# A change to a kernel

A Trainium2 kernel in raw Bass. Each change is traced through the code before it is run; then its result is given, and at the end why.

## The inputs

From the reference program:

~~~python
kernel_name = 'mk_cond_resid_d4_seqx_r4_7ab9fc'
~~~

The reference program's inputs, by name, type and shape:

~~~text
x: float32 [4, 512, 512]
cond_2048: float32 [4, 512]
L0_cond_W_ih: float32 [512, 1536]
L0_cond_W_hh: float32 [512, 1536]
L0_cond_b_ih: float32 [1536]
L0_cond_b_hh: float32 [1536]
L1_cond_coupling: float32 [512, 512]
L1_cond_bias: float32 [512]
L2_cond_rms_weight: float32 [512]
L2_cond_Wk: float32 [512, 512]
L2_cond_Wo: float32 [512, 512]
L2_cond_ln_gamma: float32 [512]
L2_cond_ln_beta: float32 [512]
~~~

## The kernel

This version passes the check below. Parts that the changes do not touch are left out, as marked.

~~~python
import math
import concourse.bass as bass
from concourse import mybir
from contextlib import ExitStack
fp32 = mybir.dt.float32
fp16 = mybir.dt.float16
i32 = mybir.dt.int32
ALU = mybir.AluOpType
ACT = mybir.ActivationFunctionType
AX = mybir.AxisListType
B, T, D = 4, 512, 512
P = 128
K = D // P
KB = K * B
G3 = 3 * K
GC = G3 * B
DT, EPS, ALPHA, BETA, CLAMP = 0.01, 0.08, 0.7, 0.8, 20.0
STEP = [DT / 2, DT / 2, DT, DT / 6]
REST = ALPHA / BETA
LINEAR = [-3.0 * (1 + 1 / STEP[0]), -3.0, -3.0, -3.0 - 6 / DT]
BLOCKS, L2_EPS = 8, 1e-6
BLOCK = T // BLOCKS
def recovery_sums():
    def vec(p=0.0, q1=0.0, q2=0.0, q3=0.0, q4=0.0):
        return [p, q1, q2, q3, q4]
    def lin(*terms):
        return [sum(c * v[i] for c, v in terms) for i in range(5)]
    p1 = vec(p=1)
    q = [vec(q1=1), vec(q2=1), vec(q3=1), vec(q4=1)]
    def slope(qs, ps):
        return lin((EPS, qs), (-EPS * BETA, ps))
    d1 = slope(q[0], p1)
    p2 = lin((1, p1), (DT / 2, d1))
    d2 = slope(q[1], p2)
    p3 = lin((1, p1), (DT / 2, d2))
    d3 = slope(q[2], p3)
    p4 = lin((1, p1), (DT, d3))
    d4 = slope(q[3], p4)
    pn = lin((1, p1), (DT / 6, d1), (DT / 3, d2), (DT / 3, d3), (DT / 6, d4))
    return [lin((-1, p2), (2 / DT, q[0])),
            lin((-1, p3), (1 / DT, q[0])),
            lin((-1, p4), (-2 / DT, q[0]), (2 / DT, q[1]), (4 / DT, q[2])),
            pn]
HALVES = 2
HK, HC = K // HALVES, KB // HALVES
GATE_ORDER = list(range(2 * K, 3 * K)) + list(range(0, 2 * K))
GATES_AFTER = [range(0, K), range(K, 2 * K), range(2 * K, G3), range(0)]
CHUNKS = T // P
GROUPS = CHUNKS * G3
def build(nc, x, cond, W_ih, W_hh, b_ih, b_hh, coupling, fhn_bias, rms_w, Wk, Wo, ln_g, ln_b, out):
    ctx = ExitStack()
    with ctx:
        def sb(name, shape, dt=fp32):
            return ctx.enter_context(nc.sbuf_tensor(name, shape, dt))
        def ps(name, shape, dt=fp32):
            return ctx.enter_context(nc.psum_tensor(name, shape, dt))
        def sem(name):
            return ctx.enter_context(nc.semaphore(name))
# ... lines 59 to 67 left out
        NS = KB + 2 * G3 + K
# ... lines 69 to 74 left out
        scale = sb("scale", [P, 3])
        sprod = sb("sprod", [P, 1])
        inv = sb("inv", [P, 2])
        kap = sb("kap", [P, 6])
# ... lines 79 to 87 left out
        qnext = sb("qnext", [P, KB])
        q1 = sb("q1", [P, KB])
        q1plain = sb("q1plain", [P, KB])
        tfull = sb("tfull", [P, KB])
        tpart = sb("tpart", [P, 2, K, 2, B], fp16)
        sq = sb("sq", [P, 4, KB])
        cub = sb("cub", [P, KB])
        qhat = sb("qhat", [P, 4, KB])
        phat = sb("phat", [P, KB])
        x1 = sb("x1", [P, 2, KB])
        uscaled = sb("uscaled", [P, KB])
        uhat = sb("uhat", [P, KB])
        drive0 = sb("drive0", [P, KB])
        pn = sb("pn", [P, KB])
        sums0 = sb("sums0", [P, 4, KB])
        sums = sb("sums", [P, 4, KB])
        term = sb("term", [P, 4, KB])
        coef = sb("coef", [P, 4, 4, KB])
        scol = sb("scol", [P, KB])
        bhat = sb("bhat", [P, KB])
        clampc = sb("clampc", [P, 2])
        clampq = sb("clampq", [P, 3])
        bank = 512
        psum = ps("psum", [P, 8 * bank])
        def triple(first, stride):
            return psum[:, first:first + 3 * stride].rearrange("p (s c) -> p s c", c=stride)
        half = bank // 2
        def in_halves(ap):
            return ap.rearrange("p (a c) -> p a c", a=HALVES)
        COPIES = 4
        def copies_in(ap):
            return ap.rearrange("p a b -> p (a b)").unsqueeze(1).broadcast_to([P, COPIES, 2 * B])
        def copies_out(first, stride, between):
            return psum[:, first:first + 2 * stride].rearrange("p (s c) -> p s c", c=stride)[
                :, :, 0:COPIES * between].rearrange("p s (r c) -> p r s c", c=between)
        stage_base = psum[:, bank:2 * bank].rearrange("p (a c) -> p a c", a=HALVES)[:, :, 0:HC]
        stage3 = [triple(0, half), triple(bank + half, half)]
        stage_out = [copies_out(0, half, KB), copies_out(2 * bank, half, KB)]
        Z_AT, Z_STRIDE = 4 * bank + 112, 400
        hn_base = psum[:, 4 * bank:4 * bank + KB]
# ... lines 128 to 131 left out
        qt = psum[:, 6 * bank:8 * bank].rearrange("p (a c) -> p a c", c=bank)[:, :, 0:HC]
# ... lines 133 to 146 left out
        def take(at, n):
            return space[:, at * D:(at + n) * D]
# ... lines 149 to 160 left out
        NB = B * BLOCKS
# ... lines 162 to 199 left out
        stage_sum = [[sem(f"stage_sum{s}{a}") for a in "ab"] for s in range(4)]
        tanh_ready = [[sem(f"tanh_ready{s}{a}") for a in "ab"] for s in range(4)]
        sq_ready = [sem(f"sq_ready{s}") for s in range(4)]
        qhat_ready = [sem(f"qhat_ready{s}") for s in range(4)]
        cub_ready = [sem(f"cub_ready{s}") for s in range(4)]
        base_ready = [sem(f"base_ready{s}") for s in range(4)]
        term_ready = [sem(f"term_ready{s}") for s in range(4)]
        sums_ready = [sem(f"sums_ready{s}") for s in range(4)]
        q1_ready, q1plain_ready, pn_ready = sem("q1_ready"), sem("q1plain_ready"), sem("pn_ready")
        x1_ready, uscaled_ready, uhat_ready = sem("x1_ready"), sem("uscaled_ready"), sem("uhat_ready")
        phat_ready, psum_p_ready, sums0_ready = sem("phat_ready"), sem("psum_p_ready"), sem("sums0_ready")
        drive0_ready, x2_ready = sem("drive0_ready"), sem("x2_ready")
        out_sem = [sem(f"out_sem{i}") for i in range(2 * K)]
        in_mats, in_rows = sem("in_mats"), sem("in_rows")
# ... lines 214 to 227 left out
        def _(sp):
            def load_x(i):
                sp.dma_start(xrow[:, i % 2, :, :], x[:, i * P:(i + 1) * P, :].rearrange("b p d -> p b d")).then_inc(in_x[i % 2], 16)
# ... lines 231 to 241 left out
            sp.dma_start(grid.rearrange("p b d -> p (b d)"),
                         cond.rearrange("b d -> (b d)").unsqueeze(0).broadcast_to([P, B * D])).then_inc(in_rows, 16)
            for dst, src in ((rms_row, rms_w), (gamma_row, ln_g), (beta_row, ln_b), (query_row, cond[1])):
                sp.dma_start(dst, src.unsqueeze(0).broadcast_to([P, D])).then_inc(in_rows, 16)
            sp.wait_ge(gi_mm, GROUPS)
            sp.dma_start(wk_row, Wk.rearrange("(n p) d -> p n d", p=P)).then_inc(in_mats, 16)
# ... lines 248 to 254 left out
        def _(pool):
            pool.memset(ident[:, :], 0.0).then_inc(ident_raw, 1)
            pool.wait_ge(ident_raw, 1)
            pool.affine_select(out=ident[:, :], in_=ident[:, :], compare_op=ALU.not_equal, fill=1.0, base=0,
                               pattern=[[-1, P]], channel_multiplier=1).then_inc(ident_ready, 1)
            sums_of = recovery_sums()
            for src in range(4):
                for r in range(4):
                    pool.memset(coef[:, src, r, :], sums_of[r][src] * (STEP[3] if src == 1 else 1.0))
            pool.iota(feature[:, :], pattern=[[-P, K]], base=0, channel_multiplier=-1,
                      allow_small_or_imprecise_dtypes=True)
            pool.wait_ge(amax_ready, 3)
            pool.partition_all_reduce(amaxa[:, :], amax[:, :], P, bass.bass_isa.ReduceOp.max).then_inc(amax_all, 1)
            pool.wait_ge(phat_ready, 1)
            def next_drive(v, t_next):
                pool.wait_ge(h_ready, v)
                if t_next >= 2:
                    pool.wait_ge(x2_ready, t_next - 1)
                pool.tensor_tensor(x1[:, t_next % 2, :], xT_all[:, t_next + 1, :, :].rearrange("p k b -> p (k b)"), h[:, :],
                                   ALU.add).then_inc(x1_ready, 1)
                pool.wait_ge(x1_ready, v)
                pool.tensor_tensor(uscaled[:, :], x1[:, t_next % 2, :], scol[:, :], ALU.mult).then_inc(uscaled_ready, 1)
                pool.wait_ge(uscaled_ready, v)
                pool.tensor_tensor(uhat[:, :], uscaled[:, :], bhat[:, :], ALU.add).then_inc(uhat_ready, 1)
            def start_sums(v):
                pool.wait_ge(uhat_ready, v)
                pool.wait_ge(phat_ready, v)
                pool.tensor_tensor(drive0[:, :], uhat[:, :], phat[:, :], ALU.subtract).then_inc(drive0_ready, 1)
                pool.tensor_tensor(sums0[:, :, :], coef[:, 0, :, :],
                                   phat[:, :].unsqueeze(1).broadcast_to([P, 4, KB]), ALU.mult).then_inc(psum_p_ready, 1)
                pool.wait_ge(psum_p_ready, v)
                pool.tensor_tensor(sums0[:, 0:3, :], sums0[:, 0:3, :],
                                   uhat[:, :].unsqueeze(1).broadcast_to([P, 3, KB]), ALU.add).then_inc(sums0_ready, 1)
            def new_x(t):
                pool.wait_ge(q1plain_ready, t + 1)
                pool.tensor_tensor(xT[:, t, :, :].rearrange("p k b -> p (k b)"), x1[:, t % 2, :], q1plain[:, :],
                                   ALU.add).then_inc(x2_ready, 1)
            pool.wait_ge(whh_ready, 1)
            pool.wait_ge(cpl_ready, 1)
            next_drive(1, 0)
            start_sums(1)
            def step(t):
                now, tail = t + 1, t + 2
                pool.wait_ge(q1_ready, now)
                pool.tensor_tensor(term[:, :, :], coef[:, 1, :, :],
                                   q1[:, :].unsqueeze(1).broadcast_to([P, 4, KB]), ALU.mult).then_inc(term_ready[0], 1)
                pool.wait_ge(sums0_ready, now)
                pool.wait_ge(term_ready[0], now)
                pool.tensor_tensor(sums[:, :, :], sums0[:, :, :], term[:, :, :], ALU.add).then_inc(sums_ready[0], 1)
                if t >= 1:
                    new_x(t - 1)
                for s in (1, 2):
                    pool.wait_ge(qhat_ready[s], now)
                    pool.wait_ge(sums_ready[s - 1], now)
                    pool.tensor_tensor(term[:, s:4, :], coef[:, 1 + s, s:4, :],
                                       qhat[:, s, :].unsqueeze(1).broadcast_to([P, 4 - s, KB]),
                                       ALU.mult).then_inc(term_ready[s], 1)
                    pool.wait_ge(term_ready[s], now)
                    pool.tensor_tensor(sums[:, s:4, :], sums[:, s:4, :], term[:, s:4, :],
                                       ALU.add).then_inc(sums_ready[s], 1)
                    if s == 1 and tail <= T:
                        next_drive(tail, now)
                if tail <= T:
                    pool.wait_ge(qhat_ready[3], now)
                    pool.wait_ge(sums_ready[2], now)
                    pool.tensor_tensor(pn[:, :], sums[:, 3, :], qhat[:, 3, :], ALU.add).then_inc(pn_ready, 1)
                    pool.wait_ge(pn_ready, now)
                    pool.tensor_scalar(phat[:, :], pn[:, :], clampc[:, 0:1], clampc[:, 1:2],
                                       ALU.min, ALU.max).then_inc(phat_ready, 1)
                    start_sums(tail)
            for t in range(T):
                step(t)
            new_x(T - 1)
# ... lines 328 to 333 left out
            for b in range(B):
                for n in range(K):
                    e = b * K + n
                    pool.wait_ge(y_ready, e + 1)
                    pool.tensor_tensor(x2s[b % 2][:, n, :], x2s[b % 2][:, n, :], beta_row, ALU.add).then_inc(shifted_ready, 1)
        @block.scalar
        def _(act):
            for src, at, n in ((cond.rearrange("b (k p) -> (b k) p", p=P), 0, KB),
                               (b_ih.rearrange("(n p) -> n p", p=P), KB, G3),
                               (b_hh.rearrange("(n p) -> n p", p=P), KB + G3, G3),
                               (fhn_bias.rearrange("(n p) -> n p", p=P), KB + 2 * G3, K)):
                act.dma_start(small[at:at + n, :], src).then_inc(in_small, 16)
            def turn_x(i):
                for b in range(B):
                    e = i * B + b
                    act.wait_ge(turned, e + 1)
                    act.activation(xT[:, i * P:(i + 1) * P, :, b].rearrange("p t k -> p k t"),
                                   bounce[e % 4].rearrange("p (k t) -> p k t", k=K), ACT.Copy).then_inc(xT_ready, 1)
            def keep_inputs(i, tiles):
                for n in tiles:
                    g = i * G3 + n
                    act.wait_ge(gi_mm, g + 1)
                    act.activation(gi[:, i * P:(i + 1) * P, n, :], gbank[g % 4].rearrange("p (t b) -> p t b", b=B),
                                   ACT.Identity, bias=bias3[:, 2, n:n + 1]).then_inc(gi_ready, 1)
            turn_x(0)
            act.wait_ge(consts_ready, 1)
            for i in range(CHUNKS):
# ... lines 361 to 366 left out
                if i == 0:
                    act.wait_ge(scales_ready, 1)
                    for k in range(K):
                        act.activation(whh[:, 0, k, :], w_row[:, k, :], ACT.Identity, scale=scale[:, 0:1]).then_inc(w_hi, 1)
            act.wait_ge(hn_base_ready, 1)
            k_gate, k_prod, k_half, k_full, k_sixth = [act.alloc_register(f"act_scale{i}") for i in range(5)]
            for n, r in enumerate((k_gate, k_prod, k_half, k_full, k_sixth)):
                act.reg_load(r, kap[0:1, n:n + 1].bitcast(i32))
            k_h = act.alloc_register("act_scale_h")
            act.reg_load(k_h, scale[0:1, 2:3].bitcast(i32))
            k_stage = [k_half, k_half, k_full, k_sixth]
            def gate_input(v, read):
                if read is not None:
                    act.wait_ge(z_sum, read)
                act.activation(rz_base.rearrange("p a (n b) -> p a n b", b=B),
                               gi[:, v - 1, 0:2 * K, :].rearrange("p (a n) b -> p a n b", a=2), ACT.Copy,
                               scale=k_prod).then_inc(gibase_ready, 1)
            def sigmoid_r(v):
                act.wait_ge(nr_sum, v)
                act.activation(rz[:, 0:KB], gates[:, KB:2 * KB], ACT.Sigmoid, scale=k_gate).then_inc(r_ready, 1)
            def sigmoid_z(v):
                act.wait_ge(z_sum, v)
                act.activation(rz[:, KB:2 * KB], gates[:, 2 * KB:3 * KB], ACT.Sigmoid, scale=k_gate).then_inc(z_ready, 1)
            def candidate(v):
                act.wait_ge(narg_ready, v)
                act.activation(cand[:, :], narg[:, :], ACT.Tanh).then_inc(cand_ready, 1)
            def h_high(v, made):
                act.wait_ge(h_ready, made)
                act.activation(hpart[:, :, 0, :], h[:, :].rearrange("p (k b) -> p k b", b=B), ACT.Copy,
                               scale=k_h).then_inc(h_hi, 1)
            for v in (1, 2):
                gate_input(v, v - 1 if v > 1 else None)
# ... lines 399 to 402 left out
            for a in range(HALVES):
                act.activation(tpart[:, 0, a * HK:(a + 1) * HK, 0, :], condT[:, a * HK:(a + 1) * HK, :], ACT.Tanh)
                act.activation(tfull[:, a * HC:(a + 1) * HC], first[:, a * HC:(a + 1) * HC], ACT.Tanh).then_inc(tanh0_ready, 1)
            coef_p = recovery_sums()[3][4]
            def step(t):
                now, tail, gru = t + 1, t + 2, t + 3
                for s in range(4):
                    for a in range(HALVES):
                        act.wait_ge(stage_sum[s][a], now)
                        arg = qt[:, a, :] if s < 3 else qnext[:, a * HC:(a + 1) * HC]
                        act.activation(tpart[:, (s + 1) % 2, a * HK:(a + 1) * HK, 0, :], arg.rearrange("p (k b) -> p k b", b=B),
                                       ACT.Tanh, scale=k_stage[s])
                        act.activation(tfull[:, a * HC:(a + 1) * HC], arg, ACT.Tanh,
                                       scale=k_stage[s]).then_inc(tanh_ready[s][a], 1)
                    if s < 3:
                        act.activation(sq[:, s + 1, :].rearrange("p (a c) -> p a c", a=HALVES), qt, ACT.Square,
                                       scale=k_stage[s]).then_inc(sq_ready[s + 1], 1)
                        act.activation(qhat[:, s + 1, :].rearrange("p (a c) -> p a c", a=HALVES), qt, ACT.Copy,
                                       scale=STEP[s] * (coef_p if s == 2 else 1.0)).then_inc(qhat_ready[s + 1], 1)
                    else:
                        if gru < T:
                            h_high(gru + 1, gru)
                        act.wait_ge(q1_ready, tail)
                        if t >= 1:
                            act.wait_ge(x2_ready, t)
                        act.activation(q1plain[:, :], q1[:, :], ACT.Copy, scale=k_sixth).then_inc(q1plain_ready, 1)
                    if s == 1 and gru <= T:
                        gate_input(gru, tail)
                        sigmoid_r(gru)
                    if s == 2 and gru <= T:
                        candidate(gru)
                        sigmoid_z(gru)
            for t in range(T):
                step(t)
            for k in range(2 * K):
                act.wait_ge(mats_turned, k + 1)
                act.activation(wkT[:, k, :] if k < K else woT[:, k - K, :], bounce[k % 4], ACT.Copy).then_inc(mats_ready, 1)
            def row_out(b, n):
                e = b * K + n
                act.wait_ge(x2_turned, e + 1)
                if b >= 2:
                    act.wait_ge(x3_ready, e - 2 * K + 1)
                act.activation(x2s[b % 2][:, n, :], bounce[e % 2], ACT.Copy).then_inc(x2s_ready, 1)
            for b in range(2):
                for n in range(K):
                    row_out(b, n)
            def distances(b):
                for k in range(K):
                    act.activation(spread[:, b, k, :], grid[:, b, :], ACT.Abs, bias=feature[:, k:k + 1]).then_inc(dist_ready, 1)
            distances(0)
            act.wait_ge(keys_mm, 1)
            act.activation(scratch[0:NB, :], pwork[0][0:NB, :], ACT.Square, accum_out=sumsq[:, :]).then_inc(sumsq_ready, 1)
            act.wait_ge(var_ready, 1)
            act.activation(root[0:NB, 0:1], newton[0:NB, 0, 0:1], ACT.Sqrt).then_inc(root_ready, 1)
            act.wait_ge(sexp_in, 1)
            act.activation(srow[:, 2, :, :], srow[:, 1, :, :], ACT.Exp).then_inc(sexp_ready, 1)
            act.wait_ge(proj_mm, 1)
            act.activation(proj4, pwork[2][0:B, :], ACT.Copy).then_inc(proj4_ready, 1)
            for b in range(B):
                act.wait_ge(projb_mm, b + 1)
                act.activation(projb[:, b, :], bounce[b], ACT.Copy).then_inc(projb_ready, 1)
            def deviation(b):
                act.wait_ge(var_ready, b + 2)
                act.activation(root[:, :], newton[:, 0, :], ACT.Sqrt).then_inc(root_ready, 1)
            def normalize(b, n):
                e = b * K + n
                act.wait_ge(rstd_ready, b + 1)
                if b >= 2:
                    act.wait_ge(out_sem[e % (2 * K)], 16)
                act.activation(normed[:, b % 2, n, :], ytile[:, n, :], ACT.Identity, bias=shift[:, b % 2, n:n + 1],
                               scale=rstd[:, b % 2, n:n + 1]).then_inc(normed_ready, 1)
            deviation(0)
            for n in range(K):
                normalize(0, n)
            distances(1)
            for b in range(B):
                for n in range(K):
                    e = b * K + n
                    act.wait_ge(x3_turned, e + 1)
                    if e >= 2:
                        act.wait_ge(sample_mm, e - 1)
                    act.activation(x3T[:, e % 2, :, :].rearrange("p k t -> p (k t)"), bounce[2 + e % 2], ACT.Copy).then_inc(x3T_ready, 1)
                    if b == 0 and n == 1:
                        deviation(1)
# ... lines 487 to 496 left out
        def _(dve):
            done = [0]
            def link(ins):
                done[0] += 1
                ins.then_inc(linked, 1)
                dve.wait_ge(linked, done[0])
# ... lines 503 to 518 left out
            def powers(lo, hi):
                link(dve.tensor_scalar(amaxa[:, lo:hi], amaxa[:, lo:hi], 2.0 ** -24, None, ALU.max))
                link(dve.tensor_scalar(pow2[:, lo:hi].bitcast(i32), amaxa[:, lo:hi].bitcast(i32), 0x7F800000, None, ALU.bitwise_and))
                link(dve.reciprocal(scale[:, lo:hi], pow2[:, lo:hi]))
                dve.tensor_scalar(scale[:, lo:hi], scale[:, lo:hi], 2.0 ** 14, None, ALU.mult).then_inc(scales_ready, 1)
# ... lines 524 to 563 left out
            def h_high(v):
                dve.tensor_scalar(hpart[:, :, 0, :], h3, s_h, None, ALU.mult).then_inc(h_hi, 1)
            def h_low(v):
                dve.wait_ge(h_hi, v)
                dve.scalar_tensor_tensor(hpart[:, :, 1, :], h3, s_h, hpart[:, :, 0, :],
                                         ALU.mult, ALU.subtract).then_inc(h_parts, 1)
            def sum_nr(v):
                dve.wait_ge(gibase_ready, v)
                dve.wait_ge(nr_mm, v)
                dve.tensor_reduce(gates[:, 0:2 * KB], gate3[0].rearrange("p s c -> p c s")[:, 0:2 * KB, :],
                                  AX.X, ALU.add).then_inc(nr_sum, 1)
            def sum_z(v):
                dve.wait_ge(z_mm, v)
                dve.tensor_reduce(gates[:, 2 * KB:3 * KB], gate3[1].rearrange("p s c -> p c s")[:, 0:KB, :],
                                  AX.X, ALU.add).then_inc(z_sum, 1)
            def reset(v):
                dve.wait_ge(r_ready, v)
                dve.tensor_tensor(gated[:, :], gates[:, 0:KB], rz[:, 0:KB], ALU.mult).then_inc(gated_ready, 1)
            def argument(v):
                dve.wait_ge(gated_ready, v)
                dve.scalar_tensor_tensor(narg[:, :].rearrange("p (k b) -> p k b", b=B),
                                         gated[:, :].rearrange("p (k b) -> p k b", b=B), kap[:, 0:1],
                                         gi[:, v - 1, 2 * K:3 * K, :],
                                         ALU.mult, ALU.add).then_inc(narg_ready, 1)
            def difference(v):
                dve.wait_ge(cand_ready, v)
                dve.tensor_tensor(hdiff[:, :], h[:, :], cand[:, :], ALU.subtract).then_inc(hdiff_ready, 1)
            def weigh(v):
                dve.wait_ge(hdiff_ready, v)
                dve.wait_ge(z_ready, v)
                dve.tensor_tensor(zdiff[:, :], rz[:, KB:2 * KB], hdiff[:, :], ALU.mult).then_inc(zdiff_ready, 1)
            def new_h(v, read=None):
                if read is not None:
                    dve.wait_ge(x1_ready, read)
                dve.wait_ge(zdiff_ready, v)
                dve.tensor_tensor(h[:, :], zdiff[:, :], cand[:, :], ALU.add).then_inc(h_ready, 1)
            dve.wait_ge(in_rows, 80)
            for c1, c2, o1, o2 in ((1.0, 0.5, ALU.add, ALU.mult), (D - 1.0, 0.0, ALU.mult, ALU.max), (D - 1.0, None, ALU.min, None)):
# ... lines 602 to 616 left out
            def split_tanh(s, a, v, ready, n):
                dve.wait_ge(ready, n)
                dve.scalar_tensor_tensor(tpart[:, s % 2, a * HK:(a + 1) * HK, 1, :],
                                         tfull[:, a * HC:(a + 1) * HC].rearrange("p (k b) -> p k b", b=B), 1.0,
                                         tpart[:, s % 2, a * HK:(a + 1) * HK, 0, :], ALU.mult, ALU.subtract).then_inc(t_parts[s][a], 1)
            for a in range(HALVES):
                split_tanh(0, a, 1, tanh0_ready, a + 1)
            def square(v):
                dve.wait_ge(q1_ready, v)
                dve.scalar_tensor_tensor(sq[:, 0, :], q1[:, :], kap[:, 5:6], q1[:, :],
                                         ALU.mult, ALU.mult).then_inc(sq_ready[0], 1)
            def cubic(s, v):
                if s == 0:
                    dve.wait_ge(sq_ready[0], v)
                    dve.scalar_tensor_tensor(cub[:, :], sq[:, 0, :], LINEAR[0], q1[:, :],
                                             ALU.add, ALU.mult).then_inc(cub_ready[0], 1)
                else:
                    dve.wait_ge(qhat_ready[s], v)
                    dve.scalar_tensor_tensor(in_halves(cub[:, :]), in_halves(sq[:, s, :]), LINEAR[s], qt,
                                             ALU.add, ALU.mult).then_inc(cub_ready[s], 1)
            def base(s, v):
                dve.wait_ge(cub_ready[s], v)
                if s == 0:
                    dve.wait_ge(drive0_ready, v)
                    dve.scalar_tensor_tensor(stage_base, in_halves(cub[:, :]), -STEP[3] / 3, in_halves(drive0[:, :]),
                                             ALU.mult, ALU.add).then_inc(base_ready[0], 1)
                else:
                    dve.wait_ge(sums_ready[s - 1], v)
                    dve.scalar_tensor_tensor(stage_base, in_halves(cub[:, :]), -STEP[s - 1] / 3, in_halves(sums[:, s - 1, :]),
                                             ALU.mult, ALU.add).then_inc(base_ready[s], 1)
            def sum_stage(s, a, v):
                dve.wait_ge(base_ready[s], v)
                dve.wait_ge(stage_mm[s][a], v)
                dve.tensor_reduce(qt[:, a, :] if s < 3 else qnext[:, a * HC:(a + 1) * HC],
                                  stage3[a].rearrange("p s c -> p c s")[:, 0:HC, :],
                                  AX.X, ALU.add).then_inc(stage_sum[s][a], 1)
            def clip(v):
                if v > 1:
                    dve.wait_ge(q1plain_ready, v - 1)
                dve.wait_ge(stage_sum[3][1], v)
                dve.tensor_scalar(q1[:, :], qnext[:, :], clampq[:, 0:1], clampq[:, 1:2],
                                  ALU.min, ALU.max).then_inc(q1_ready, 1)
            square(1)
            cubic(0, 1)
            base(0, 1)
            def step(t):
                now, tail, gru = t + 1, t + 2, t + 3
                gated_step = gru <= T
                sum_stage(0, 0, now)
                sum_stage(0, 1, now)
                split_tanh(1, 0, now, tanh_ready[0][0], now)
                split_tanh(1, 1, now, tanh_ready[0][1], now)
                cubic(1, now)
                base(1, now)
                sum_stage(1, 0, now)
                sum_stage(1, 1, now)
                split_tanh(2, 0, now, tanh_ready[1][0], now)
                split_tanh(2, 1, now, tanh_ready[1][1], now)
                cubic(2, now)
                base(2, now)
                if gated_step:
                    sum_nr(gru)
                sum_stage(2, 0, now)
                sum_stage(2, 1, now)
                if gated_step:
                    reset(gru)
                split_tanh(3, 0, now, tanh_ready[2][0], now)
                if gated_step:
                    argument(gru)
                split_tanh(3, 1, now, tanh_ready[2][1], now)
                cubic(3, now)
                if gated_step:
                    difference(gru)
                    sum_z(gru)
                base(3, now)
                sum_stage(3, 0, now)
                if gated_step:
                    weigh(gru)
                sum_stage(3, 1, now)
                if gated_step:
                    new_h(gru)
                if tail <= T:
                    split_tanh(0, 0, tail, tanh_ready[3][0], now)
                clip(now)
                if tail <= T:
                    split_tanh(0, 1, tail, tanh_ready[3][1], now)
                    square(tail)
                    if gru < T:
                        h_low(gru + 1)
                    cubic(0, tail)
                    base(0, tail)
# ... lines 708 to 710 left out
            for n in range(BLOCKS):
                dve.tensor_reduce(blk[:, :, :, n], xT[:, n * BLOCK:(n + 1) * BLOCK, :, :].rearrange("p t k b -> p k b t"),
                                  AX.X, ALU.add).then_inc(blk_ready, 1)
            then = link
            def rsqrt(rows_n, cols, var_done, root_sem, v, out_ap):
                dve.wait_ge(root_sem, v)
                a, r, w = newton[0:rows_n, 0, 0:cols], newton[0:rows_n, 1, 0:cols], newton[0:rows_n, 2, 0:cols]
                then(dve.reciprocal(r, root[0:rows_n, 0:cols]))
                then(dve.tensor_tensor(w, r, r, ALU.mult))
                then(dve.tensor_tensor(w, w, a, ALU.mult))
                then(dve.tensor_scalar(w, w, -0.5, 1.5, ALU.mult, ALU.add))
                then(dve.tensor_tensor(out_ap, r, w, ALU.mult))
# ... lines 723 to 744 left out
            def turn_to_weights(b):
                for k in range(K):
                    e = b * K + k
                    dve.wait_ge(dist_ready, e + 1)
                    dve.tensor_scalar(spread[:, b, k, :], spread[:, b, k, :], 1.0, 1.0, ALU.min, ALU.subtract).then_inc(spread_ready, 1)
# ... lines 750 to 764 left out
            def scale_of(b):
                dve.tensor_scalar(newton[:, 0, :], moments[:, b % 2, :, 1], L2_EPS, None, ALU.add).then_inc(var_ready, 1)
                rsqrt(P, K, None, root_ready, b + 2, rstd[:, b % 2, :])
                dve.scalar_tensor_tensor(shift[:, b % 2, :], moments[:, b % 2, :, 0], -1.0, rstd[:, b % 2, :],
                                         ALU.mult, ALU.mult).then_inc(rstd_ready, 1)
                dve.wait_ge(rstd_ready, b + 1)
            def add_x2(b, n):
                e = b * K + n
                dve.wait_ge(normed_ready, e + 1)
                dve.tensor_tensor(x3[:, b % 2, n, :], normed[:, b % 2, n, :], gamma_row, ALU.mult).then_inc(scaled_ready, 1)
                dve.wait_ge(shifted_ready, e + 1)
                dve.wait_ge(scaled_ready, e + 1)
                dve.tensor_tensor(x3[:, b % 2, n, :], x3[:, b % 2, n, :], x2s[b % 2][:, n, :], ALU.add).then_inc(x3_ready, 1)
# ... lines 778 to 802 left out
        def _(pe):
            pe.wait_ge(ident_ready, 1)
            def turn_x(i):
                pe.wait_ge(in_x[i % 2], 16 * (i // 2 + 1))
                for b in range(B):
                    e = i * B + b
                    if e >= 4:
                        pe.wait_ge(xT_ready, e - 3)
                    for k in range(K):
                        mm = pe.transpose(bounce[e % 4][:, k * P:(k + 1) * P], xrow[:, i % 2, b, k * P:(k + 1) * P],
                                          ident[:, :])
                    mm.then_inc(turned, 1)
# ... lines 815 to 844 left out
            def gates_mm(c):
                n = GATE_ORDER[c]
                part, col, last = (0, c * B, 2 * K - 1) if c < 2 * K else (1, (c - 2 * K) * B, G3 - 1)
                for k in range(K):
                    for w in range(2):
                        mm = pe.matmul(gate_out[part][:, :, :, col:col + B], whh[:, w, k, n * P:(n + 1) * P],
                                       copies_in(hpart[:, k, :, :]), start=(col == 0 and k == 0 and w == 0),
                                       stop=(c == last and k == K - 1 and w == 1), skip_group_check=True)
                if c == 2 * K - 1:
                    mm.then_inc(nr_mm, 1)
                if c == G3 - 1:
                    mm.then_inc(z_mm, 1)
# ... lines 857 to 861 left out
            def stage_products(s, ks, ns):
                for n in ns:
                    a, col = n // HK, n % HK * B
                    for k in ks:
                        for w in range(2):
                            mm = pe.matmul(stage_out[a][:, :, :, col:col + B], cpl[:, w, k, n * P:(n + 1) * P],
                                           copies_in(tpart[:, s % 2, k, :, :]), start=(col == 0 and k == 0 and w == 0),
                                           stop=(n % HK == HK - 1 and k == K - 1 and w == 1), skip_group_check=True)
                return mm
            k_first, k_second = range(HK), range(HK, K)
            def step(now, gru):
                for s in range(4):
                    pe.wait_ge(t_parts[s][0], now)
                    stage_products(s, k_first, range(HK + 1))
                    pe.wait_ge(t_parts[s][1], now)
                    stage_products(s, k_second, range(HK)).then_inc(stage_mm[s][0], 1)
                    stage_products(s, k_first, range(HK + 1, K))
                    stage_products(s, k_second, range(HK, K)).then_inc(stage_mm[s][1], 1)
                    if gru is not None:
                        if s == 0:
                            pe.wait_ge(h_parts, gru)
                        for c in GATES_AFTER[s]:
                            gates_mm(c)
# ... lines 885 to 890 left out
            for k in range(2 * K):
                if k == 0:
                    pe.wait_ge(stage_sum[3][1], T)
                if k >= 4:
                    pe.wait_ge(mats_ready, k - 3)
                for n in range(K):
                    row = wk_row if k < K else wo_row
                    mm = pe.transpose(bounce[k % 4][:, n * P:(n + 1) * P], row[:, n, (k % K) * P:(k % K + 1) * P], ident[:, :])
                mm.then_inc(mats_turned, 1)
            def turn_x2(b, n):
                e = b * K + n
                if e < 2:
                    pe.wait_ge(mats_ready, K + 1 + e)
                else:
                    pe.wait_ge(x2s_ready, e - 1)
                if 2 * K <= e < 2 * K + 2:
                    pe.wait_ge(projb_ready, B)
                for k in range(K):
                    mm = pe.transpose(bounce[e % 2][:, k * P:(k + 1) * P], xT[:, n * P:(n + 1) * P, k, b], ident[:, :])
                mm.then_inc(x2_turned, 1)
# ... lines 911 to 934 left out
            def turn_x3(e):
                b, n = divmod(e, K)
                pe.wait_ge(x3_ready, e + 1)
                if e >= 2:
                    pe.wait_ge(x3T_ready, e - 1)
                for k in range(K):
                    mm = pe.transpose(bounce[2 + e % 2][:, k * P:(k + 1) * P], x3[:, b % 2, n, k * P:(k + 1) * P], ident[:, :])
                mm.then_inc(x3_turned, 1)
# ... lines 943 to 959 left out
_INS = ['x', 'cond_2048', 'L0_cond_W_ih', 'L0_cond_W_hh', 'L0_cond_b_ih', 'L0_cond_b_hh', 'L1_cond_coupling',
        'L1_cond_bias', 'L2_cond_rms_weight', 'L2_cond_Wk', 'L2_cond_Wo', 'L2_cond_ln_gamma', 'L2_cond_ln_beta']
_OUTS = [((B, T, D), 'float32')]
def kernel(**inputs):
# ... lines 964 to 969 left out
    for name in _INS:
        a = _np.ascontiguousarray(inputs[name])
        arrays[f"in_{name}_dram"] = a
        args.append(nc.dram_tensor(f"in_{name}_dram", a.shape, _mybir.dt.from_np(a.dtype), kind="ExternalInput").ap())
    for i, (shape, dtype) in enumerate(_OUTS):
        dt = _mybir.dt.from_np(_np.dtype(dtype))
        args.append(nc.dram_tensor(f"out_{i}_dram", shape, dt, kind="ExternalOutput").ap())
# ... lines 977 to 981 left out
~~~

## The check

Each version is built for the chip and then run in the instruction-level simulator with its race detector on. The run must end, and the outputs must be finite and agree with the reference within bounds. A version can fail by a data race, a semaphore race, a deadlock, NaN or inf, wrong values, a read of memory that it has not written, or a refusal by the build. The simulator fills memory that was never written with NaN and refuses most reads of bytes that still belong to an earlier tile.

## Change 1, to the kernel above

~~~diff
--- before.py
+++ after.py
@@ -91,18 +91,15 @@
         tfull = sb("tfull", [P, KB])
         tpart = sb("tpart", [P, 2, K, 2, B], fp16)
         sq = sb("sq", [P, 4, KB])
-        cub = sb("cub", [P, KB])
-        qhat = sb("qhat", [P, 4, KB])
         phat = sb("phat", [P, KB])
         x1 = sb("x1", [P, 2, KB])
         uscaled = sb("uscaled", [P, KB])
         uhat = sb("uhat", [P, KB])
         drive0 = sb("drive0", [P, KB])
         pn = sb("pn", [P, KB])
-        sums0 = sb("sums0", [P, 4, KB])
+        pterm = sb("pterm", [P, 4, KB])
         sums = sb("sums", [P, 4, KB])
-        term = sb("term", [P, 4, KB])
-        coef = sb("coef", [P, 4, 4, KB])
+        qterm = sb("qterm", [P, 4, 4, KB])
         scol = sb("scol", [P, KB])
         bhat = sb("bhat", [P, KB])
         clampc = sb("clampc", [P, 2])
@@ -121,6 +118,8 @@
             return psum[:, first:first + 2 * stride].rearrange("p (s c) -> p s c", c=stride)[
                 :, :, 0:COPIES * between].rearrange("p s (r c) -> p r s c", c=between)
         stage_base = psum[:, bank:2 * bank].rearrange("p (a c) -> p a c", a=HALVES)[:, :, 0:HC]
+        scratch_at = bank + 2 * HC
+        cub, square0, clipped, lowest = [psum[:, scratch_at + i * KB:scratch_at + (i + 1) * KB] for i in range(4)]
         stage3 = [triple(0, half), triple(bank + half, half)]
         stage_out = [copies_out(0, half, KB), copies_out(2 * bank, half, KB)]
         Z_AT, Z_STRIDE = 4 * bank + 112, 400
@@ -200,14 +199,14 @@
         stage_sum = [[sem(f"stage_sum{s}{a}") for a in "ab"] for s in range(4)]
         tanh_ready = [[sem(f"tanh_ready{s}{a}") for a in "ab"] for s in range(4)]
         sq_ready = [sem(f"sq_ready{s}") for s in range(4)]
-        qhat_ready = [sem(f"qhat_ready{s}") for s in range(4)]
+        qterm_ready = [sem(f"qterm_ready{s}") for s in range(4)]
+        pterm_ready, clipped_ready = sem("pterm_ready"), sem("clipped_ready")
         cub_ready = [sem(f"cub_ready{s}") for s in range(4)]
         base_ready = [sem(f"base_ready{s}") for s in range(4)]
-        term_ready = [sem(f"term_ready{s}") for s in range(4)]
         sums_ready = [sem(f"sums_ready{s}") for s in range(4)]
         q1_ready, q1plain_ready, pn_ready = sem("q1_ready"), sem("q1plain_ready"), sem("pn_ready")
         x1_ready, uscaled_ready, uhat_ready = sem("x1_ready"), sem("uscaled_ready"), sem("uhat_ready")
-        phat_ready, psum_p_ready, sums0_ready = sem("phat_ready"), sem("psum_p_ready"), sem("sums0_ready")
+        phat_ready, sums0_ready = sem("phat_ready"), sem("sums0_ready")
         drive0_ready, x2_ready = sem("drive0_ready"), sem("x2_ready")
         out_sem = [sem(f"out_sem{i}") for i in range(2 * K)]
         in_mats, in_rows = sem("in_mats"), sem("in_rows")
@@ -257,10 +256,6 @@
             pool.wait_ge(ident_raw, 1)
             pool.affine_select(out=ident[:, :], in_=ident[:, :], compare_op=ALU.not_equal, fill=1.0, base=0,
                                pattern=[[-1, P]], channel_multiplier=1).then_inc(ident_ready, 1)
-            sums_of = recovery_sums()
-            for src in range(4):
-                for r in range(4):
-                    pool.memset(coef[:, src, r, :], sums_of[r][src] * (STEP[3] if src == 1 else 1.0))
             pool.iota(feature[:, :], pattern=[[-P, K]], base=0, channel_multiplier=-1,
                       allow_small_or_imprecise_dtypes=True)
             pool.wait_ge(amax_ready, 3)
@@ -272,19 +267,12 @@
                     pool.wait_ge(x2_ready, t_next - 1)
                 pool.tensor_tensor(x1[:, t_next % 2, :], xT_all[:, t_next + 1, :, :].rearrange("p k b -> p (k b)"), h[:, :],
                                    ALU.add).then_inc(x1_ready, 1)
-                pool.wait_ge(x1_ready, v)
-                pool.tensor_tensor(uscaled[:, :], x1[:, t_next % 2, :], scol[:, :], ALU.mult).then_inc(uscaled_ready, 1)
                 pool.wait_ge(uscaled_ready, v)
                 pool.tensor_tensor(uhat[:, :], uscaled[:, :], bhat[:, :], ALU.add).then_inc(uhat_ready, 1)
-            def start_sums(v):
+            def first_drive(v):
                 pool.wait_ge(uhat_ready, v)
                 pool.wait_ge(phat_ready, v)
                 pool.tensor_tensor(drive0[:, :], uhat[:, :], phat[:, :], ALU.subtract).then_inc(drive0_ready, 1)
-                pool.tensor_tensor(sums0[:, :, :], coef[:, 0, :, :],
-                                   phat[:, :].unsqueeze(1).broadcast_to([P, 4, KB]), ALU.mult).then_inc(psum_p_ready, 1)
-                pool.wait_ge(psum_p_ready, v)
-                pool.tensor_tensor(sums0[:, 0:3, :], sums0[:, 0:3, :],
-                                   uhat[:, :].unsqueeze(1).broadcast_to([P, 3, KB]), ALU.add).then_inc(sums0_ready, 1)
             def new_x(t):
                 pool.wait_ge(q1plain_ready, t + 1)
                 pool.tensor_tensor(xT[:, t, :, :].rearrange("p k b -> p (k b)"), x1[:, t % 2, :], q1plain[:, :],
@@ -292,36 +280,32 @@
             pool.wait_ge(whh_ready, 1)
             pool.wait_ge(cpl_ready, 1)
             next_drive(1, 0)
-            start_sums(1)
+            first_drive(1)
             def step(t):
                 now, tail = t + 1, t + 2
-                pool.wait_ge(q1_ready, now)
-                pool.tensor_tensor(term[:, :, :], coef[:, 1, :, :],
-                                   q1[:, :].unsqueeze(1).broadcast_to([P, 4, KB]), ALU.mult).then_inc(term_ready[0], 1)
+                pool.wait_ge(pterm_ready, now)
+                pool.tensor_tensor(pterm[:, 0:3, :], pterm[:, 0:3, :],
+                                   uhat[:, :].unsqueeze(1).broadcast_to([P, 3, KB]), ALU.add).then_inc(sums0_ready, 1)
+                pool.wait_ge(qterm_ready[0], now)
                 pool.wait_ge(sums0_ready, now)
-                pool.wait_ge(term_ready[0], now)
-                pool.tensor_tensor(sums[:, :, :], sums0[:, :, :], term[:, :, :], ALU.add).then_inc(sums_ready[0], 1)
+                pool.tensor_tensor(sums[:, :, :], pterm[:, :, :], qterm[:, 0, :, :], ALU.add).then_inc(sums_ready[0], 1)
                 if t >= 1:
                     new_x(t - 1)
                 for s in (1, 2):
-                    pool.wait_ge(qhat_ready[s], now)
+                    pool.wait_ge(qterm_ready[s], now)
                     pool.wait_ge(sums_ready[s - 1], now)
-                    pool.tensor_tensor(term[:, s:4, :], coef[:, 1 + s, s:4, :],
-                                       qhat[:, s, :].unsqueeze(1).broadcast_to([P, 4 - s, KB]),
-                                       ALU.mult).then_inc(term_ready[s], 1)
-                    pool.wait_ge(term_ready[s], now)
-                    pool.tensor_tensor(sums[:, s:4, :], sums[:, s:4, :], term[:, s:4, :],
+                    pool.tensor_tensor(sums[:, s:4, :], sums[:, s:4, :], qterm[:, s, s:4, :],
                                        ALU.add).then_inc(sums_ready[s], 1)
                     if s == 1 and tail <= T:
                         next_drive(tail, now)
                 if tail <= T:
-                    pool.wait_ge(qhat_ready[3], now)
+                    pool.wait_ge(qterm_ready[3], now)
                     pool.wait_ge(sums_ready[2], now)
-                    pool.tensor_tensor(pn[:, :], sums[:, 3, :], qhat[:, 3, :], ALU.add).then_inc(pn_ready, 1)
+                    pool.tensor_tensor(pn[:, :], sums[:, 3, :], qterm[:, 3, 3, :], ALU.add).then_inc(pn_ready, 1)
                     pool.wait_ge(pn_ready, now)
                     pool.tensor_scalar(phat[:, :], pn[:, :], clampc[:, 0:1], clampc[:, 1:2],
                                        ALU.min, ALU.max).then_inc(phat_ready, 1)
-                    start_sums(tail)
+                    first_drive(tail)
             for t in range(T):
                 step(t)
             new_x(T - 1)
@@ -374,6 +358,8 @@
                 act.reg_load(r, kap[0:1, n:n + 1].bitcast(i32))
             k_h = act.alloc_register("act_scale_h")
             act.reg_load(k_h, scale[0:1, 2:3].bitcast(i32))
+            k_c = act.alloc_register("act_scale_c")
+            act.reg_load(k_c, scale[0:1, 1:2].bitcast(i32))
             k_stage = [k_half, k_half, k_full, k_sixth]
             def gate_input(v, read):
                 if read is not None:
@@ -403,7 +389,25 @@
             for a in range(HALVES):
                 act.activation(tpart[:, 0, a * HK:(a + 1) * HK, 0, :], condT[:, a * HK:(a + 1) * HK, :], ACT.Tanh)
                 act.activation(tfull[:, a * HC:(a + 1) * HC], first[:, a * HC:(a + 1) * HC], ACT.Tanh).then_inc(tanh0_ready, 1)
-            coef_p = recovery_sums()[3][4]
+            sums_of = recovery_sums()
+            def stage_terms(s):
+                for r in range(s + 1, 4):
+                    ins = act.activation(in_halves(qterm[:, s + 1, r, :]), qt, ACT.Copy, scale=STEP[s] * sums_of[r][s + 2])
+                ins.then_inc(qterm_ready[s + 1], 1)
+            def first_terms(v):
+                act.wait_ge(phat_ready, v)
+                for r in range(4):
+                    ins = act.activation(pterm[:, r, :], phat[:, :], ACT.Copy, scale=sums_of[r][0])
+                ins.then_inc(pterm_ready, 1)
+                act.wait_ge(q1_ready, v)
+                for r in range(4):
+                    ins = act.activation(qterm[:, 0, r, :], q1[:, :], ACT.Copy, scale=STEP[3] * sums_of[r][1])
+                ins.then_inc(qterm_ready[0], 1)
+            def scaled_drive(v):
+                act.wait_ge(x1_ready, v)
+                act.activation(uscaled[:, :], x1[:, (v - 1) % 2, :], ACT.Copy, scale=k_c).then_inc(uscaled_ready, 1)
+            first_terms(1)
+            scaled_drive(1)
             def step(t):
                 now, tail, gru = t + 1, t + 2, t + 3
                 for s in range(4):
@@ -414,14 +418,19 @@
                                        ACT.Tanh, scale=k_stage[s])
                         act.activation(tfull[:, a * HC:(a + 1) * HC], arg, ACT.Tanh,
                                        scale=k_stage[s]).then_inc(tanh_ready[s][a], 1)
-                    if s < 3:
-                        act.activation(sq[:, s + 1, :].rearrange("p (a c) -> p a c", a=HALVES), qt, ACT.Square,
+                    if s < 2:
+                        act.activation(in_halves(sq[:, s + 1, :]), qt, ACT.Square,
                                        scale=k_stage[s]).then_inc(sq_ready[s + 1], 1)
-                        act.activation(qhat[:, s + 1, :].rearrange("p (a c) -> p a c", a=HALVES), qt, ACT.Copy,
-                                       scale=STEP[s] * (coef_p if s == 2 else 1.0)).then_inc(qhat_ready[s + 1], 1)
-                    else:
+                        stage_terms(s)
+                    if s == 2:
+                        stage_terms(s)
+                        act.activation(in_halves(sq[:, s + 1, :]), qt, ACT.Square,
+                                       scale=k_stage[s]).then_inc(sq_ready[s + 1], 1)
+                    if s == 3:
                         if gru < T:
                             h_high(gru + 1, gru)
+                        if tail <= T:
+                            first_terms(tail)
                         act.wait_ge(q1_ready, tail)
                         if t >= 1:
                             act.wait_ge(x2_ready, t)
@@ -429,6 +438,8 @@
                     if s == 1 and gru <= T:
                         gate_input(gru, tail)
                         sigmoid_r(gru)
+                    if s == 1 and tail <= T:
+                        scaled_drive(tail)
                     if s == 2 and gru <= T:
                         candidate(gru)
                         sigmoid_z(gru)
@@ -623,26 +634,28 @@
                 split_tanh(0, a, 1, tanh0_ready, a + 1)
             def square(v):
                 dve.wait_ge(q1_ready, v)
-                dve.scalar_tensor_tensor(sq[:, 0, :], q1[:, :], kap[:, 5:6], q1[:, :],
+                dve.wait_ge(clipped_ready, v)
+                dve.scalar_tensor_tensor(square0, q1[:, :], kap[:, 5:6], clipped,
                                          ALU.mult, ALU.mult).then_inc(sq_ready[0], 1)
             def cubic(s, v):
                 if s == 0:
                     dve.wait_ge(sq_ready[0], v)
-                    dve.scalar_tensor_tensor(cub[:, :], sq[:, 0, :], LINEAR[0], q1[:, :],
+                    dve.scalar_tensor_tensor(cub, square0, LINEAR[0], q1[:, :],
                                              ALU.add, ALU.mult).then_inc(cub_ready[0], 1)
                 else:
-                    dve.wait_ge(qhat_ready[s], v)
-                    dve.scalar_tensor_tensor(in_halves(cub[:, :]), in_halves(sq[:, s, :]), LINEAR[s], qt,
+                    dve.wait_ge(sq_ready[s], v)
+                    dve.wait_ge(qterm_ready[s], v)
+                    dve.scalar_tensor_tensor(in_halves(cub), in_halves(sq[:, s, :]), LINEAR[s], qt,
                                              ALU.add, ALU.mult).then_inc(cub_ready[s], 1)
             def base(s, v):
                 dve.wait_ge(cub_ready[s], v)
                 if s == 0:
                     dve.wait_ge(drive0_ready, v)
-                    dve.scalar_tensor_tensor(stage_base, in_halves(cub[:, :]), -STEP[3] / 3, in_halves(drive0[:, :]),
+                    dve.scalar_tensor_tensor(stage_base, in_halves(cub), -STEP[3] / 3, in_halves(drive0[:, :]),
                                              ALU.mult, ALU.add).then_inc(base_ready[0], 1)
                 else:
                     dve.wait_ge(sums_ready[s - 1], v)
-                    dve.scalar_tensor_tensor(stage_base, in_halves(cub[:, :]), -STEP[s - 1] / 3, in_halves(sums[:, s - 1, :]),
+                    dve.scalar_tensor_tensor(stage_base, in_halves(cub), -STEP[s - 1] / 3, in_halves(sums[:, s - 1, :]),
                                              ALU.mult, ALU.add).then_inc(base_ready[s], 1)
             def sum_stage(s, a, v):
                 dve.wait_ge(base_ready[s], v)
@@ -651,11 +664,17 @@
                                   stage3[a].rearrange("p s c -> p c s")[:, 0:HC, :],
                                   AX.X, ALU.add).then_inc(stage_sum[s][a], 1)
             def clip(v):
+                dve.wait_ge(stage_sum[3][1], v)
+                dve.scalar_tensor_tensor(clipped, qnext[:, :], clampq[:, 0:1], lowest,
+                                         ALU.min, ALU.max).then_inc(clipped_ready, 1)
                 if v > 1:
                     dve.wait_ge(q1plain_ready, v - 1)
-                dve.wait_ge(stage_sum[3][1], v)
-                dve.tensor_scalar(q1[:, :], qnext[:, :], clampq[:, 0:1], clampq[:, 1:2],
-                                  ALU.min, ALU.max).then_inc(q1_ready, 1)
+                dve.wait_ge(qterm_ready[0], v)
+                dve.scalar_tensor_tensor(q1[:, :], qnext[:, :], clampq[:, 0:1], lowest,
+                                         ALU.min, ALU.max).then_inc(q1_ready, 1)
+            link(dve.memset(lowest, 1.0))
+            link(dve.tensor_scalar(lowest, lowest, clampq[:, 1:2], None, ALU.mult))
+            dve.tensor_copy(clipped, q1[:, :]).then_inc(clipped_ready, 1)
             square(1)
             cubic(0, 1)
             base(0, 1)
~~~

### Trace

1. Hunks in order.
 - Buffers: SBUF `cub`, `qhat`, `sums0`, `term`, `coef` go. `pterm` [P,4,KB] and `qterm` [P,4,4,KB] come.
 - PSUM: `cub, square0, clipped, lowest` are four KB-wide slices from `scratch_at = bank + 2 * HC`.
 - Semaphores: `qhat_ready`, `term_ready`, `psum_p_ready` go; `qterm_ready`, `pterm_ready`, `clipped_ready` come.
 - Pool: no `coef` memsets and no products; `first_drive` replaces `start_sums`; the `uhat` add into `pterm` opens `step`.
 - ACT: register `k_c`, and `stage_terms`, `first_terms`, `scaled_drive`.
 - DVE: `square`, `cubic`, `base`, `clip` use the PSUM slices; `lowest` and `clipped` are set before `square(1)`.

2. PSUM geometry. KB = 16, HC = 8, bank = 512. `cub` is columns 528..543, `square0` 544..559, `clipped` 560..575, `lowest` 576..591, all in bank 1. `stage_base` uses 512..519 and 768..775, so there is no overlap. `stage_out[0]` writes from columns 0 and 256 (bank 0), and `stage_out[1]` starts at `2 * bank` (bank 2). TensorE therefore stays out of bank 1 during stage products. `stage3` reads columns 512.. and 768.. there, on DVE. Inside the loop the printed stage code makes bank 1 DVE-only.

3. Operand legality. The Trainium skill allows a VectorE instruction at most one tensor input from PSUM. `square`: `q1` SBUF, `clipped` PSUM. `cubic(0)`: `square0` PSUM, `q1` SBUF. `cubic(s)`: `sq` SBUF, `qt` PSUM. `base`: `cub` PSUM with `sums` or `drive0` in SBUF. `clip`: `qnext` SBUF, `lowest` PSUM. One each, fp32 writes throughout. No Pool instruction names a PSUM slice.

4. Are the coefficients the same? The old stage-s term used `coef[:, 1 + s, s:4]`, that is `sums_of[r][1+s]`, times `qt * STEP[s-1]`. New `stage_terms(0)` writes `qterm[:, 1, 1..3]` with `STEP[0] * sums_of[r][2]`; `stage_terms(2)` writes only `qterm[:, 3, 3]` with `STEP[2] * sums_of[3][4]`. Pool reads `qterm[:, s, s:4, :]` and `qterm[:, 3, 3, :]`, all written. `pterm` uses source 0 and `qterm[:, 0]` uses `STEP[3] * sums_of[r][1]`. They match. Whether `k_c` (`scale[0:1, 1:2]`) equals `scol` depends on lines left out.

5. Does `first_terms` deadlock? Step t=0, ACT s=3: `phat_ready >= 2` needs Pool's `pn`, which needs `qterm_ready[3] >= 1`, set at s=2. `q1_ready >= 2` needs `clip(1)`, which waits `stage_sum[3][1] >= 1` and `qterm_ready[0] >= 1`, set by `first_terms(1)`. `split_tanh(0, 0, 2, ...)` before it needs `tanh_ready[3][0]`, incremented earlier in ACT's s=3. No cycle. At t=T-1, `tail <= T` is false, so `first_terms` is skipped; `clip(T)` needs `qterm_ready[0] >= T`, supplied at t=T-2.

6. Does `scaled_drive(tail)` block? It waits `x1_ready >= tail` at s=1. Pool reaches that add after `qterm_ready[1]` and `new_x(t-1)`, which needs `q1plain_ready >= t`, set in the previous ACT step. `h_ready >= tail` came from step t-1. Pool then waits `uscaled_ready`, which ACT supplies. ACT's preceding `sigmoid_r(gru)` needs `sum_nr` after `base(2)`, whose `sums_ready[1]` Pool increments before `next_drive`. In the prologue, `x1_ready` 1 needs nothing from `uscaled`. The queues advance.

7. Overwrites in the loop. `pterm` and `qterm[:, 0]` are rewritten after `phat_ready >= tail`, which Pool increments after reading both. `phat` is rewritten after Pool waited `pterm_ready >= now`. `qt` is overwritten by the next `sum_stage` after `cubic` waited both `sq_ready[s]` and `qterm_ready[s]`, covering both ACT orders. `q1` is overwritten after `q1plain_ready >= v-1` and `qterm_ready[0] >= v`; Pool no longer reads it. `uhat` is rewritten after `sums0_ready` of the step. `sums` at the next step waits `qterm_ready[0]`, downstream of `q1_ready` and thus of `base(3)`.

8. First reads. `lowest`: memset and multiply, each under `link`. `tensor_copy(clipped, q1)` has no direct `q1_ready` wait. The initial `q1` write is in left-out lines; if it is an earlier DVE instruction, the two completed links that follow it on a strict FIFO queue put it behind. `square(1)` waits `clipped_ready >= 1`. These counts agree.

9. The end of the loop. Bank 1 now has DVE accesses after the last stage sum, which it did not have before. `clip(T)` does, after `stage_sum[3][1] >= T`: write `clipped` with `lowest` as input, then `q1` with `lowest` again. Formerly `clip` touched only SBUF. On PE the matrix turns begin with `if k == 0: pe.wait_ge(stage_sum[3][1], T)` and then transpose into `bounce[k % 4][:, n * P:(n + 1) * P]`, n = 0..3, a full 512-column bank per k. Is anything between that wait and k=1 tied to `clip(T)`? `pe.wait_ge(mats_ready, k - 3)` starts at k=4. `q1_ready` and `clipped_ready` appear in no printed PE wait. So PE and `clip(T)` leave the same semaphore value and run side by side.

10. Is a `bounce` slice bank 1? Its definition is left out. Each `bounce` fills a whole bank, and there are four of them. `gbank`, also indexed modulo 4, is filled from the same input phase, which suggests the two take the eight banks four apiece. The `k == 0` wait is on the last reader of `stage3[1]`, columns 768.. onward in banks 1 and 2, which is the wait needed if `bounce` covers banks 0 to 3. A placement in banks 4 to 7 is not excluded, since `qt` in 6 and 7 also has last reads before that sum. The wait favours banks 0 to 3 without proving it.

11. If bank 1 is `bounce[1]`, the k=1 transposes write columns 512..1023 while `clipped` is written at 560..575 and `lowest` read at 576..591, in the same bank and quadrants. The Trainium skill states that TensorE writing and VectorE reading or writing one bank × quadrant at once is a collision, to be guarded with a semaphore. The four k=0 transposes that come first only delay PE; they are no order against DVE. A timing in which `clip(T)` finishes first would still leave the pair unordered.

12. Weighing. In-loop dataflow, operands and waits hold on the printed lines. The exposed place is the reuse of bank 1 after the loop: `clip` gained PSUM accesses after the increment that releases PE, and PE's release was not moved to `q1_ready`. The residual doubts are where `bounce` lies and what `scol` holds. The forecast is a data race between `clip(T)` and the matrix transposes, first met at the end of the recurrence.

Verdict before the run: it fails with a data race (chance of passing: 36 in 100).

### Result

The version failed with a data race.

~~~text
PsumBankConflict: PSUM bank conflict (core 0): PE WRITE(psum) and the earlier DVE WRITE(psum) both use PSUM bank 1, partitions 0-31, and nothing orders them: the earlier instruction is DVE instruction #17974 and engine PE is only synchronized with DVE instructions through #17973.
Prior Instruction I-89166 : DVE TensorScalarPtr wait:S[stage_sum3b]>=512 out=[dt.float32@psum_set+560:[[4096, 128], [1, 16]]] in=[dt.float32@qnext_set:[[16, 128], [1, 16]], dt.float32@clampq_set:[[3, 128], [1, 1]], dt.float32@psum_set+576:[[4096, 128], [1, 16]]] op0=AluOpType.min reverse0=False op1=AluOpType.max reverse1=False apply_transpose=False is_tensor_scalar_addr=False is_scalar_tensor_tensor=True is_tensor_tensor_scan=False negate_second_output=False  update:S[clipped_ready]++1
Current Instruction I-90864 :  PE Matmult out=[dt.float32@psum_set+512:[[4096, 128], [1, 128]]] in=[dt.float32@ident_set:[[128, 128], [1, 128]], dt.float32@wih_set+128:[[6144, 128], [1, 128]]] start_tensor_calc=True stop_tensor_calc=True is_transpose=True tile_size=(128, 128) tile_position=(0, 0) 
~~~

## Trying a fix

Steps 9 and 11 found this fault: DVE #17974 is the `clipped` write of `clip(T)` at PSUM column 560, and the PE transpose writes from 512. PE's wait covers only #17973; it must cover the later `q1` write too, which reads `lowest` at 576.

~~~diff
--- before.py
+++ after.py
@@ -910,5 +910,5 @@
             for k in range(2 * K):
                 if k == 0:
-                    pe.wait_ge(stage_sum[3][1], T)
+                    pe.wait_ge(q1_ready, T + 1)
                 if k >= 4:
                     pe.wait_ge(mats_ready, k - 3)
~~~

`clip(T)` raises `q1_ready` to T + 1 on its last bank 1 access, behind the `clipped` write and the stage sum on DVE's queue. ACT already waits for that count, and nothing `clip(T)` needs comes from the matrix turns, so a deadlock is unlikely. One wait replaces another and no memory is added. The remaining risk is a later fault that the stopped run hid, or wrong values; both look less likely than a pass. Chance of passing: 87 in 100.

The patched version passed the check.

The pass bears out the cause, and the check found no second fault behind it. It is a run in the simulator, not on a chip. That `q1_ready` reaches T + 1 only with `clip(T)` rests on a single first increment in left-out lines, which the pass fits. The patch cures the race. It gives up the overlap of `clip(T)` with the k=0 transposes. A wait on `q1_ready` at `k == 1`, with the stage-sum wait kept at `k == 0`, is another place, provided `bounce[0]` lies outside bank 1; that definition is left out.

## Why change 1 failed

The rule is that two engines on one PSUM bank and the same 32-partition quadrant must be ordered; the check's refusal states it, and the Trainium skill's PSUM page makes overlap of a TensorE write with a VectorE access a `PSUM_COLLISION` that can corrupt data. Before the change `clip` used only SBUF, so the stage sum was DVE's last access to bank 1 before the matrix turns. A chip is exposed whenever the timing overlaps, though no chip run shows it.

The trace in hindsight. The forecast was right, by the right cause; steps 9 and 11 decided it. Step 10 rested on the left-out definition of `bounce`; the message settles that k=1 writes bank 1, but not the suggestion that `bounce` and `gbank` take four banks each. Step 4 left `scol` against `k_c` open, and step 8 the first `q1` write. The patched version keeps those lines, so the check accepts them there. It also keeps the last `clipped` write and the `lowest` read, now with PE waiting behind both.

To carry over. When a change moves an operand from SBUF into a PSUM bank that is reused later, find the wait that hands the bank to the next engine and check that it covers the new last access, including the final loop trip.
